# A change to a kernel

A Trainium2 kernel in raw Bass. Each change is traced through the code before it is run; then its result is given, and at the end why.

## The inputs

From the reference program:

~~~python
kernel_name = 'mk_conv_preact_d2_conv_nchw64_8ecc4f'
_drawn_inputs = setup_inputs
def setup_inputs(seed: int = 0):
    np.random.seed(seed)
    _w = jnp.asarray
    def _rec_inputs():
        import jax
        import jax.numpy as jnp
        _gk = jax.random.key(seed)
        x = -0.000125 + 0.9999 * jax.random.normal(jax.random.fold_in(_gk, 1), (8, 64, 256, 256), jnp.float32)
        return x
    x = _rec_inputs()
    def _L0_conv_setup():
        import jax, jax.numpy as jnp
        import numpy as np
        from jax import lax
        KERNEL = 3
        STRIDE = 1
        PADDING = 1
        DILATION = 1
        key = jax.random.key(seed)
        k1, k2, k3, k4, k5 = jax.random.split(key, 5)
        B, C, H, W = (8, 64, 256, 256)
        x = jax.random.normal(k1, (B, C, H, W), dtype=jnp.float32)
        depthwise_weights = jax.random.normal(k2, (C, 1, KERNEL, KERNEL), dtype=jnp.float32)
        pointwise_weights = jax.random.normal(k3, (C, C, 1, 1), dtype=jnp.float32)
        attention_weights = jax.random.normal(k4, (C, C), dtype=jnp.float32)
        global_attention_weight = jax.random.normal(k5, (C, C), dtype=jnp.float32)
        return {'x': x, 'depthwise_weights': depthwise_weights, 'pointwise_weights': pointwise_weights, 'attention_weights': attention_weights, 'global_attention_weight': global_attention_weight}
    _L0_conv_all = _L0_conv_setup()
    _L0_conv_in = {k: v for k, v in _L0_conv_all.items() if k in ('depthwise_weights', 'pointwise_weights', 'attention_weights', 'global_attention_weight', )}
    del _L0_conv_all
    def _L1_conv_setup():
        import jax, jax.numpy as jnp
        import numpy as np
        from jax import lax
        B, CIN, COUT, K, H, W = (32, 64, 64, 3, 160, 160)
        STRIDE, PAD = (1, 1)
        key = jax.random.key(seed)
        kx, kw = jax.random.split(key)
        x = jax.random.normal(kx, (B, CIN, H, W), dtype=jnp.float32)
        fan_in, fan_out = (CIN * K * K, COUT * K * K)
        std = float(np.sqrt(2.0 / (fan_in + fan_out)))
        w = jax.random.normal(kw, (COUT, CIN, K, K), dtype=jnp.float32) * std
        return {'x': x, 'w': w}
    _L1_conv_all = _L1_conv_setup()
    _L1_conv_in = {k: v for k, v in _L1_conv_all.items() if k in ('w', )}
    del _L1_conv_all
    return {
        "x": x,
        "L0_conv_depthwise_weights": _L0_conv_in["depthwise_weights"],
        "L0_conv_pointwise_weights": _L0_conv_in["pointwise_weights"],
        "L0_conv_attention_weights": _L0_conv_in["attention_weights"],
        "L0_conv_global_attention_weight": _L0_conv_in["global_attention_weight"],
        "L1_conv_w": _L1_conv_in["w"],
    }
def setup_inputs(seed=0):
    import zlib
    import numpy as np
    out = dict(_drawn_inputs(seed))
    spreads = {}
    factors = {}
    for name, (base, spread) in spreads.items():
        noise = np.random.default_rng([zlib.crc32(name.encode()), seed]).standard_normal(out[name].shape)
        drawn = base * np.exp(spread * noise) if base else spread * noise
        out[name] = jnp.asarray(drawn.astype(out[name].dtype))
    for name, factor in factors.items():
        out[name] = (out[name] * factor).astype(out[name].dtype)
    return out
~~~

## The kernel

This version passes the check below. Parts that the changes do not touch are left out, as marked.

~~~python
from contextlib import ExitStack
import concourse.bass as bass
import numpy as np
from concourse import mybir
F32 = mybir.dt.float32
F16 = mybir.dt.float16
I16 = mybir.dt.int16
I32 = mybir.dt.int32
ALU = mybir.AluOpType
ACT = mybir.ActivationFunctionType
AX = mybir.AxisListType
RMAX = bass.bass_isa.ReduceOp.max
ds = bass.ds
C = 64
G = 4
HOME = 9
LEAD = 6
DOUBLES = 8
NORMS = 8
SLOTS = 16
PIECES = 16
EPS = 1e-5
PACK = 1536.0
MAGIC = 12582912.0
XSCALE = 64.0
WEXP = 2.0 ** 14
class Chunk:
    def __init__(self, v, off):
        self.i = 4 * v + off
        self.par = off % 2
        self.q = off % 4
        self.half = 2 * v + off // 2
    def at(self, *numbers):
        return isinstance(self.i, int) and self.i in numbers
def conv_preact(nc, x, att, gatt, pwT, dw, w1T, w1n, ident, same_group, members, out):
    NB, _, H, W = x.shape
    NP = H // 2
    NC = NP // G
    NH = NC // 2
    NS = NC - HOME
    HW = W // 2
    PW = W + 2
    HPW = HW + 2
    CE = G * W
    NPIECE = NC // PIECES if NC % PIECES == 0 else 1
    NPIECES = NC // NPIECE
    assert NC == 32 and HOME % 2 == 1
    xv = x.rearrange("b c (s r) w -> b r c s w", r=2)
    ov = out.rearrange("b c (s r) w -> b r c s w", r=2)
    x4 = x.rearrange("b c (q s) w -> b c q (s w)", s=G)
    def place(par, i):
        if isinstance(i, int) and i < HOME:
            return (par * HOME + i) * CE
        return (i + HOME) * CE
    def taken(par, ch):
        at = place(par, ch.i)
        if ch.at(0):
            return [(at, 0, G + 1)]
        if ch.at(HOME - 1):
            return [(at + W, 1, G - 1), (place(par, HOME), G, 1)]
        if ch.at(NC - 1):
            return [(at + W, 1, G - 1)]
        return [(at + W, 1, G)]
    def kept(ch):
        if ch.at(0):
            return [(SLOTS - 1, 0, 1), (0, 1, G)]
        return [(G * ch.q, 1, G - 1 if ch.at(NC - 1) else G)]
    def buf(ch, j):
        return 2 * G - 1 if j == 0 else G * ch.par + j - 1
    STEPS = [(0, ())] + [(a, (2 * a - 2, 2 * a - 1)) for a in range(1, DOUBLES)]
    STEPS += [(a, (a + LEAD,)) for a in range(DOUBLES, NC - LEAD)] + [(a, ()) for a in range(NC - LEAD, NC)]
    LOOP = (4, 7)
    assert STEPS[4 * LOOP[0] - LEAD][1] == (4 * LOOP[0],)
    taken_at = [s for s in range(HOME, NC - LEAD) for _ in range(2 if s in (12, 14, 16, 18, 20, 22) else 1)]
    homes_at = {5: 26, 6: 26, 7: 27, 8: 27, 0: 27, 1: 28, 2: 28, 3: 28, 4: 29}
    begun_at = [3, 4, 4, 5, 5] + [s - 4 for s in taken_at[5:]]
    assert len(taken_at) == NS and all(begun_at[j] > taken_at[j - HOME] for j in range(HOME, NS))
    LOADS = [4 if k < NS % HOME else 3 for k in range(HOME)]
    class Part:
        def __init__(self, j=None, k=None):
            self.home = j is None
            self.place = k if self.home else j % HOME
            self.i = k if self.home else HOME + j
            self.turn = LOADS[self.place] - 1 if self.home else j // HOME
            self.j = j
    def parts_at(step):
        return ([Part(j=j) for j in range(NS) if taken_at[j] == step]
                + [Part(k=k) for k in homes_at if homes_at[k] == step])
    def begun(step):
        return ([Part(j=j) for j in range(NS) if begun_at[j] == step]
                + [Part(k=k) for k in homes_at if homes_at[k] - 3 == step])
    with ExitStack() as ctx:
        def sb(name, shape, dt):
            return ctx.enter_context(nc.sbuf_tensor(name, shape, dt))
        def sem(name):
            return ctx.enter_context(nc.semaphore(name))
        psA = ctx.enter_context(nc.psum_tensor("psA", [128, 2, CE], F32))
        psB = ctx.enter_context(nc.psum_tensor("psB", [128, 2, CE // 2], F32))
        psS = ctx.enter_context(nc.psum_tensor("psS", [128, 512], F32))
        ring = sb("ring", [128, (NC + HOME) * CE], F32)
        xc = sb("xc", [128, G + 1, W], F32)
        xn = sb("xn", [128, 2 * G, PW], F16)
        xh = sb("xh", [128, SLOTS, PW], F16)
        xl = sb("xl", [128, SLOTS, PW], F16)
        sg = sb("sg", [128, 2 * G, PW], F16)
# ... lines 106 to 113 left out
        small = sb("small", [C, 2, 4], F32)
        xflat = xc[:].rearrange("p a w -> p (a w)")
        W0f = xflat[:, 0:768].rearrange("p (d k m) -> p d k m", d=3, k=4)
        w0tf = sg[:].rearrange("p a w -> p (a w)").bitcast(F32)[:, 0:768]
# ... lines 118 to 121 left out
        attx, expd = (rflat[0:C, (9 + 2 * k) * C:(11 + 2 * k) * C].rearrange("p (a c) -> p a c", a=2)
                      for k in range(2))
        nflat = xn[:].rearrange("p a w -> p (a w)").bitcast(F32)
        pwt, idt, GT = (nflat[0:C, k * C:(k + 1) * C] for k in range(3))
        MT = nflat[:, 3 * C:4 * C]
# ... lines 127 to 134 left out
        columns = sb("columns", [128, 10], F32)
        magic, spare, early, mean0, rstd0, shift0, mean1, nmean1, osc, wmean = (columns[:, k:k + 1]
                                                                                for k in range(10))
        w_in = sem("w_in")
        piece_in = [sem(f"piece_in{p}") for p in range(NPIECES)]
        ld = [sem("ring_load_even"), sem("ring_load_odd")]
        ldp = [sem(f"place_load{k}") for k in range(HOME)]
        stored = [sem("store_even"), sem("store_odd")]
        chain = sem("vector_chain")
# ... lines 144 to 146 left out
        exps = sem("exps")
        w1sign = sem("w1sign")
        prep_mm = sem("weight_matmuls")
        mt_rdy = sem("mt_ready")
        w0_blocks = sem("w0_blocks")
        abs_rdy = sem("abs_ready")
        amax_rdy = sem("amax_ready")
        scale_rdy = sem("scale_ready")
        w0_rdy = sem("w0_ready")
        amax_all = sem("amax_all")
        w_rdy = sem("weights_ready")
        gt_rdy = sem("gt_ready")
        u_rdy = sem("u_ready")
        bn_done = sem("bn_done")
        bnr_done = sem("bn_of_ring_done")
        part_turns = sem("part_turns")
        load_turns = sem("load_turns")
        xc_rdy = sem("xc_ready")
        norm_rdy = sem("norm_ready")
        xn_rdy = sem("xhigh_plain_ready")
        xh_rdy = sem("xhigh_ready")
        xl_rdy = sem("xlow_ready")
        a_mm = sem("a_products")
        a_post = sem("a_added")
        straight_left = sem("straight_left_bank")
        cross_left = sem("crossing_left_bank")
        sign_left = sem("crossing_left_signs")
        bank_turns = sem("bank_turns")
        sum_rdy = sem("sum_ready")
        avg_rdy = sem("avg_ready")
        mean1_rdy = sem("mean1_ready")
        sg_rdy = sem("signs_ready")
        pk_rdy = sem("packed_ready")
        b_mm = sem("b_products")
        rnd_rdy = sem("rounded_ready")
        suma_rdy = sem("suma_ready")
        y_rdy = sem("y_ready")
        aggr_rdy = sem("aggr_ready")
        gath_rdy = sem("stats_gathered")
        var_rdy = sem("var_ready")
        sqrt_rdy = sem("sqrt_ready")
        LO, HI = (0, C), (C, 128)
        def ld_count(img, ch):
            return (img - 1) * (NS // 2 + ch.par) + ch.half - HOME // 2 + ch.par
        def norm_count(img, ch):
            if isinstance(img, int) and img == 0:
                return ch.i + 1
            return NC + (img - 1) * NORMS + ch.i + 1
        block = ctx.enter_context(nc.Block())
        @block.sync
        def _(sp):
            def load_chunk(img, ch, freed):
                n = ld_count(img, ch) - 1
                if not (isinstance(n, int) and n < 1) and not (ch.i < HOME + 2):
                    sp.wait_ge(ld[ch.par], 32 * n)
                sp.wait_ge(stored[ch.par], 32 * freed)
                at = place(img % 2, ch.i)
                for r in range(2):
                    sp.dma_start(ring[64 * r:64 * r + 64, ds(at, CE)],
                                 xv[img, r, :, ds(ch.i * G, G), :]).then_inc(ld[ch.par], 16)
            def load_part(img, part):
                at = place(img % 2, part.place)
                if part.turn == 0:
                    if not isinstance(img, int) or img > 1:
                        wait_stored(img - 2, Chunk(0, part.place))
                else:
                    last = part.place + HOME * (part.turn - 1)
                    sp.wait_ge(bn_done, (img - 1) * NS + last + 1)
                    sp.sem_inc(load_turns, 1)
                for r in range(2):
                    src = x4[img, :, ds(2 * part.i + r, 1), :]
                    if part.home:
                        src = xv[img, r, :, ds(part.i * G, G), :]
                    sp.dma_start(ring[64 * r:64 * r + 64, ds(at, CE)], src).then_inc(ldp[part.place], 16)
            def store_chunk(img, ch):
                sp.wait_ge(y_rdy, img * NC + ch.i + 1)
                n = img * NH + ch.half
                if not ch.at(0, 1):
                    sp.wait_ge(stored[ch.par], 32 * n)
                at = place(img % 2, ch.i)
                for r in range(2):
                    sp.dma_start(ov[img, r, :, ds(ch.i * G, G), :],
                                 ring[64 * r:64 * r + 64, ds(at, CE)]).then_inc(stored[ch.par], 16)
            def wait_stored(img, ch):
                sp.wait_ge(stored[ch.par], 32 * (img * NH + ch.half + 1))
            def load_piece(p):
                for r in range(2):
                    lo, hi = p * NPIECE, (p + 1) * NPIECE
                    for a, b in ((lo, min(hi, HOME)), (max(lo, HOME), hi)):
                        if a < b:
                            sp.dma_start(ring[64 * r:64 * r + 64, ds(place(0, a), (b - a) * CE)],
                                         xv[0, r, :, a * G:b * G, :]).then_inc(piece_in[p], 16)
            weights = ((attx[:, 0, :], att), (attx[:, 1, :], gatt), (pwt, pwT), (idt, ident),
                       (grp[:], same_group), (member[:], members), (dwt[0:C], dw), (dwt[C:128], dw),
                       (w1t[0:C], w1T), (w1t[C:128], w1T), (w1m[0:C, :], w1n), (w1m[C:128, :], w1n))
            for k, (dst, src) in enumerate(weights):
                sp.dma_start(dst, src).then_inc(w_in, 16)
                if k % 4 == 3:
                    load_piece(k // 4)
            for p in range(len(weights) // 4, NPIECES):
                load_piece(p)
            for j in range(NS):
# ... lines 249 to 251 left out
            def image(b, stats):
                for s in range(1, NC):
                    done = [Chunk(0, u) for u in STEPS[s - 1][1]]
                    for u in done:
                        store_chunk(b, u)
                    if stats:
                        for part in begun(s):
                            load_part(b + 2, part)
                    for u in done:
                        if u.i >= HOME:
                            load_chunk(b + 1, u, b * NH + u.half + 1)
# ... lines 263 to 270 left out
        def _(pool):
            for edge in (0, PW - 1):
                nc.gpsimd.memset(xh[:, :, edge:edge + 1], 0.0).then_inc(pz, 1)
                nc.gpsimd.memset(xl[:, :, edge:edge + 1], 0.0).then_inc(pz, 1)
            nc.gpsimd.memset(magic[:], MAGIC).then_inc(pz, 1)
            pool.wait_ge(amax_rdy, 1)
            nc.gpsimd.partition_all_reduce(wst[:, 1:2], wst[:, 0:1], 128, RMAX).then_inc(amax_all, 1)
            pool.wait_ge(w0_rdy, 2)
            nc.gpsimd.tensor_tensor(W0[:, 1], W0t, W0[:, 0], ALU.subtract).then_inc(w_rdy, 1)
            pool.wait_ge(w_rdy, 2)
            for edge in (0, PW - 1):
                nc.gpsimd.memset(sg[:, :, edge:edge + 1], 0.0).then_inc(pz, 1)
                nc.gpsimd.memset(xn[:, :, edge:edge + 1], 0.0).then_inc(pz, 1)
            def low_part(img, ch):
                n = img * NC + ch.i
                pool.wait_ge(xn_rdy, n + 1)
                for slot, j, rows in kept(ch):
                    k = buf(ch, j)
                    ins = nc.gpsimd.tensor_tensor(xl[:, slot:slot + rows, 1:W + 1], xc[:, j:j + rows],
                                                  xn[:, k:k + rows, 1:W + 1], ALU.subtract)
                ins.then_inc(xl_rdy, 1)
            def image(img):
                for i in range(4):
                    low_part(img, Chunk(0, i))
                with pool.Fori(1, NC // 4 - 1) as v:
                    for q in range(4):
                        low_part(img, Chunk(v, q))
                for i in range(NC - 4, NC):
                    low_part(img, Chunk(0, i))
            image(0)
            with pool.Fori(0, NB - 1) as b:
                image(b + 1)
        @block.scalar
        def _(act):
            for k in range(2):
                act.wait_ge(chain, 4)
                nc.scalar.activation(expd[:, k, :], attx[:, k, :], ACT.Exp, bias=small[:, k, 1:2],
                                     accum_out=small[:, k, 2:3]).then_inc(exps, 1)
            act.wait_ge(w_in, 16 * 12)
            nc.scalar.activation(w1s, w1t, ACT.Sign).then_inc(w1sign, 1)
            act.wait_ge(exps, 2)
            nc.scalar.activation(early[0:C, :], small[:, 1, 2:3], ACT.Sqrt)
            act.wait_ge(w1sign, 1)
            for (p0, p1), rows in ((LO, (1, 0, 2)), (HI, (2, 1, 0))):
                for k, dy in enumerate(rows):
                    ins = nc.scalar.activation(W1[p0:p1, :, k, :], w1s[p0:p1, 3 * dy:3 * dy + 3, :], ACT.Copy)
            ins.then_inc(w_rdy, 1)
            act.wait_ge(mt_rdy, 1)
            for (p0, p1), rows in ((LO, (2, 1, 1, 0)), (HI, (1, 0, 2, 1))):
                for k, dy in enumerate(rows):
                    for dx in range(3):
                        ins = nc.scalar.activation(W0f[p0:p1, dx, k, :], MT[p0:p1, :], ACT.Copy,
                                                   scale=dwt[p0:p1, 3 * dy + dx:3 * dy + dx + 1])
            ins.then_inc(w0_blocks, 1)
            act.wait_ge(w0_blocks, 1)
            nc.scalar.activation(W0t, W0f, ACT.Abs).then_inc(abs_rdy, 1)
            act.wait_ge(scale_rdy, 1)
            nc.scalar.activation(W0t, W0f, ACT.Copy, scale=wst[:, 5:6]).then_inc(w0_rdy, 1)
            nc.scalar.activation(W0[:, 0], W0f, ACT.Copy, scale=wst[:, 5:6]).then_inc(w0_rdy, 1)
            act.wait_ge(pz, 9)
            def slots_free(img, ch):
                n = img * NC + ch.i
                if not (isinstance(n, int) and n < 2):
                    act.wait_ge(a_mm, n - 1)
                    act.wait_ge(xl_rdy, n - 1)
            def high_part(img, ch):
                act.wait_ge(xc_rdy, norm_count(img, ch))
                slots_free(img, ch)
                for slot, j, rows in kept(ch):
                    k = buf(ch, j)
                    ins = nc.scalar.activation(xn[:, k:k + rows, 1:W + 1], xc[:, j:j + rows], ACT.Copy)
                ins.then_inc(xn_rdy, 1)
                for (i0, i1), (o0, o1) in ((LO, HI), (HI, LO)):
                    for slot, j, rows in kept(ch):
                        ins = nc.scalar.activation(xh[o0:o1, slot:slot + rows, 1:W + 1], xc[i0:i1, j:j + rows],
                                                   ACT.Copy)
                ins.then_inc(xh_rdy, 1)
            def normalised_parts(img, ch):
                n = img * NC + ch.i
                act.wait_ge(norm_rdy, img + 1)
                for c in (ch, ch.next):
                    if HOME <= c.i < NC:
                        act.wait_ge(ld[c.par], 32 * ld_count(img, c))
                slots_free(img, ch)
                act.wait_ge(xl_rdy, n)
                if ch.at(NORMS):
                    act.wait_ge(xh_rdy, n)
                (slot, j0, rows0), = kept(ch)
                for at, j, rows in taken(img % 2, ch):
                    nc.scalar.activation(xc[:, j:j + rows], ring[:, ds(at, rows * W)], ACT.Identity,
                                         bias=shift0[:, 0:1], scale=rstd0[:, 0:1])
                for at, j, rows in taken(img % 2, ch):
                    k = buf(ch, j)
                    ins = nc.scalar.activation(xn[:, k:k + rows, 1:W + 1], ring[:, ds(at, rows * W)], ACT.Identity,
                                               bias=shift0[:, 0:1], scale=rstd0[:, 0:1])
                ins.then_inc(xn_rdy, 1)
                for (i0, i1), (o0, o1) in ((LO, HI), (HI, LO)):
                    for at, j, rows in taken(img % 2, ch):
                        k = slot + j - j0
                        ins = nc.scalar.activation(xh[o0:o1, k:k + rows, 1:W + 1], ring[i0:i1, ds(at, rows * W)],
                                                   ACT.Identity, bias=shift0[i0:i1, 0:1], scale=rstd0[i0:i1, 0:1])
                ins.then_inc(xh_rdy, 1)
            def signs(img, ch):
                n = img * NC + ch.i
                if ch.at(0):
                    act.wait_ge(mean1_rdy, img + 1)
                else:
                    act.wait_ge(pk_rdy, n if ch.at(1) else n - 1)
                pieces = taken(img % 2, ch)
                if ch.at(0):
                    at = pieces[0][0]
                    pieces = [(at, 0, 1), (at + W, 1, G)]
                for at, j, rows in pieces:
                    k = buf(ch, j)
                    ins = nc.scalar.activation(sg[:, k:k + rows, 1:W + 1], ring[:, ds(at, rows * W)], ACT.Sign,
                                               bias=nmean1[:, 0:1])
                ins.then_inc(sg_rdy, 1)
            def round_b(img, ch):
                n = img * NC + ch.i
                act.wait_ge(b_mm, n + 1)
                if not ch.at(0, 1):
                    act.wait_ge(y_rdy, n - 1)
                nc.scalar.activation(rnd[:, ch.par], psB[:, ch.par], ACT.Identity, bias=magic[:, 0:1],
                                     scale=1.0 / PACK).then_inc(rnd_rdy, 1)
            def square_root(img):
                act.wait_ge(var_rdy, img + 1)
                nc.scalar.activation(st[:, 6:7], st[:, 5:6], ACT.Sqrt).then_inc(sqrt_rdy, 1)
            square_root(0)
            for i in range(4):
                high_part(0, Chunk(0, i))
            with act.Fori(1, NC // 4 - 1) as v:
                for q in range(4):
                    high_part(0, Chunk(v, q))
            for i in range(NC - 4, NC):
                high_part(0, Chunk(0, i))
            square_root(1)
            high_part(1, Chunk(0, 0))
            def chunk(i):
                ch = Chunk(0, i)
                ch.next = Chunk(0, i + 1)
                return ch
            def image(b, stats):
                high_part(b + 1, Chunk(0, 1))
                for u in STEPS[1][1]:
                    signs(b, Chunk(0, u))
                for s in range(1, NC):
                    if s < NC - 1:
                        for u in STEPS[s + 1][1]:
                            signs(b, Chunk(0, u))
                        if s + 1 < NORMS:
                            high_part(b + 1, Chunk(0, s + 1))
                        else:
                            normalised_parts(b + 1, chunk(s + 1))
                    for u in STEPS[s][1]:
                        round_b(b, Chunk(0, u))
                    if s == NC - 2 and stats:
                        square_root(b + 2)
                if stats:
                    high_part(b + 2, Chunk(0, 0))
            with act.Fori(0, NB - 2) as b:
                image(b, True)
            image(NB - 2, False)
            last = NB - 1
            signs(last, Chunk(0, 0))
            for u in range(4):
                signs(last, Chunk(0, u + 1))
                round_b(last, Chunk(0, u))
            with act.Fori(1, NC // 4 - 1) as v:
                for q in range(4):
                    signs(last, Chunk(v, q + 1))
                    round_b(last, Chunk(v, q))
            for u in range(NC - 4, NC):
                if u < NC - 1:
                    signs(last, Chunk(0, u + 1))
                round_b(last, Chunk(0, u))
        @block.tensor
        def _(pe):
# ... lines 448 to 453 left out
            def mean_average(count):
                pe.wait_ge(sum_rdy, count)
                pe.matmul(psS[:, 0:1], grp[:], st[:, 0:1], start=True, stop=True).then_inc(avg_rdy, 1)
            def gather_stats(img):
                pe.wait_ge(aggr_rdy, img + 1)
                pe.matmul(psS[:, 0:8], grp[:], aggr4[:].rearrange("p a k -> p (a k)"), start=True,
                          stop=True).then_inc(gath_rdy, 1)
            def columns(ch, first, pairs, width):
                slot = (G * ch.q + first - 1) % SLOTS
                cut = min(pairs, SLOTS - slot)
                out = [(slot, cut, 0, cut * width)]
                if cut < pairs:
                    out.append((0, pairs - cut, cut * width, pairs * width))
                return out
            def above_of(ch, g):
                if ch.at(0) and g == 0:
                    return [(SLOTS - 1, 1, W, 2 * W)]
                return columns(ch, 2 * g - 1, 2, W)
            def below_of(ch, g):
                below = columns(ch, 2 * g + 1, 2, W)
                if ch.at(NC - 1) and g == 1:
                    return [(below[0][0], 1, 0, W)]
                return below
            def piece(out0, src0, bank, weights, src, places, width, start, stop):
                for k, (slot, rows, c0, c1) in enumerate(places):
                    mm = pe.matmul(bank[out0:out0 + C, c0:c1], weights[src0:src0 + C, :],
                                   src[src0:src0 + C, slot:slot + rows, width[0]:width[0] + width[1]],
                                   start=start and k == 0, stop=stop and k + 1 == len(places))
                return mm
            def pair(cross, bank, src, dx, width, low, high, start, stop):
                piece(0, C if cross else 0, bank, low[0], src, low[1], (dx, width), start, stop)
                return piece(C, 0 if cross else C, bank, high[0], src, high[1], (dx, width), start, stop)
            def own(ch, g, part, dx, cross, start, stop=False):
                high = part < 2
                src = xh if high else xl
                at = columns(ch, 2 * g, 2, W)
                blk = 0 if high else 2
                wt = W0[:, part % 2, dx]
                return pair(cross, psA[:, ch.par, 2 * W * g:2 * W * g + 2 * W], src, dx, W,
                            (wt[:, blk, :], at), (wt[:, blk + 1, :], at), start, stop)
            def beside(ch, g, part, dx, stop=False):
                bank = psA[:, ch.par, 2 * W * g:2 * W * g + 2 * W]
                wt = W0[:, part % 2, dx]
                if part < 2:
                    return pair(False, bank, xh, dx, W, (wt[:, 3, :], above_of(ch, g)),
                                (wt[:, 2, :], below_of(ch, g)), False, stop)
                return pair(True, bank, xl, dx, W, (wt[:, 1, :], above_of(ch, g)),
                            (wt[:, 0, :], below_of(ch, g)), False, stop)
            def sign_own(ch, dx, cross, start, stop=False):
                at = columns(ch, 0, G, HW)
                return pair(cross, psB[:, ch.par], pk, dx, HW, (W1[:, dx, 0, :], at), (W1[:, dx, 1, :], at),
                            start, stop)
            def sign_beside(ch, dx):
                above = columns(ch, -1, G, HW)
                if ch.at(0):
                    above = [(SLOTS - 1, 1, HW, 2 * HW), (0, 2, 2 * HW, G * HW)]
                below = columns(ch, 1, G, HW)
                if ch.at(NC - 1):
                    below = [(below[0][0], G - 1, 0, (G - 1) * HW)]
                return pair(True, psB[:, ch.par], pk, dx, HW, (W1[:, dx, 2, :], above), (W1[:, dx, 2, :], below),
                            False, False)
            def bank_free(sem, count):
                pe.wait_ge(sem, count)
                pe.sem_inc(bank_turns, 1)
            def beside_plain(ch, dx):
                k = G * ch.par
                below = (k + 2, 2, 0, 2 * W) if not ch.at(NC - 1) else (k + 2, 1, 0, W)
                return pair(True, psA[:, ch.par, 2 * W:4 * W], xn, dx, W, (W0[:, 0, dx, 1, :], [(k, 2, 0, 2 * W)]),
                            (W0[:, 0, dx, 0, :], [below]), False, False)
# ... lines 523 to 560 left out
            def straight_signs(img, u, j):
                if j == 0:
                    bank_free(sign_left, img * NC + u.i + 1)
                mm = sign_own(u, j, False, False, j == 2)
                if j == 2:
                    mm.then_inc(b_mm, 1)
# ... lines 567 to 579 left out
            def layer0_begins(img, a):
                n = img * NC + a.i
                pe.wait_ge(xh_rdy, n + 1)
                if not (isinstance(n, int) and n < 2):
                    pe.wait_ge(a_post, n - 1)
                pe.sem_inc(bank_turns, 1)
            def step_alone(img, a, between=None):
                layer0_begins(img, a)
                for k in range(29):
                    if k < 13:
                        crossing_layer0(img, a, k, 1)
                    elif k >= 17:
                        crossing_layer0(img, a, k - 4, 1)
                    straight_layer0(img, a, k, 1)
                    if between is not None and k == 10:
                        between()
# ... lines 596 to 631 left out
            def step_signs(img, u):
                for k in range(6):
                    crossing_signs(img, u, k)
                for k in range(3):
                    straight_signs(img, u, k)
# ... lines 637 to 646 left out
            def steps(b, order, stats):
                for a, us in order:
                    if len(us) == 2:
                        step_two(b + 1, Chunk(0, a), Chunk(0, us[0]), Chunk(0, us[1]))
                    elif len(us) == 1:
                        step_one(b + 1, Chunk(0, a), Chunk(0, us[0]))
                    elif a == 0:
                        step_alone(b + 1, Chunk(0, a), lambda: mean_average(b + 1))
                    elif a == NC - 2 and stats:
                        step_alone(b + 1, Chunk(0, a), lambda: gather_stats(b + 2))
                    else:
                        step_alone(b + 1, Chunk(0, a))
            def image(b, stats):
                steps(b, STEPS[:4 * LOOP[0] - LEAD], False)
                with pe.Fori(*LOOP) as v:
                    for q in range(4):
                        step_one(b + 1, Chunk(v, q - LEAD), Chunk(v, q))
                steps(b, STEPS[4 * LOOP[1] - LEAD:], stats)
# ... lines 665 to 676 left out
        def _(dve):
            done = [0]
            def link(ins):
                done[0] += 1
                ins.then_inc(chain, 1)
                dve.wait_ge(chain, done[0])
            def bn_tuples(src, s):
                for g in range(CE // 512):
                    ins = nc.vector.bn_stats(bnt[:, ds(2 * s + g, 1), :].rearrange("p a s -> p (a s)"),
                                             src[:, 512 * g:512 * g + 512])
                return ins
            def stats_piece(p):
                lo, hi = p * NPIECE, (p + 1) * NPIECE
                dve.wait_ge(piece_in[p], 32 * (2 if lo < HOME < hi else 1))
                for i in range(lo, hi):
                    at = place(0, i)
                    ins = bn_tuples(ring[:, at:at + CE], i)
                return ins
            stats_piece(0)
            stats_piece(1)
            dve.wait_ge(w_in, 16 * 12)
            for k in range(2):
                link(nc.vector.reduce_max(small[:, k, 0:1], attx[:, k, :], AX.X))
                link(nc.vector.tensor_scalar(small[:, k, 1:2], small[:, k, 0:1], -1.0, None, ALU.mult))
            stats_piece(2)
            dve.wait_ge(exps, 2)
            for k in range(2):
                link(nc.vector.reciprocal(small[:, k, 3:4], small[:, k, 2:3]))
                ins = nc.vector.tensor_scalar(soft[:, k, :], expd[:, k, :], small[:, k, 3:4], None, ALU.mult)
            ins.then_inc(gt_rdy, 1)
            stats_piece(3)
            dve.wait_ge(prep_mm, 1)
            nc.vector.tensor_copy(GT, psS[0:C, 0:C])
            nc.vector.tensor_copy(U2[:, 0, :], psB[0:C, 0, 0:C])
            nc.vector.tensor_copy(U2[:, 1, :], psB[0:C, 0, 0:C]).then_inc(u_rdy, 1)
            stats_piece(4)
            dve.wait_ge(prep_mm, 2)
            nc.vector.tensor_copy(MT, psB[:, 1, 0:C]).then_inc(mt_rdy, 1)
            link(nc.vector.tensor_scalar(w1m, w1m, 1.0, -1.0, ALU.min, ALU.max))
# ... lines 716 to 719 left out
            stats_piece(6)
            dve.wait_ge(abs_rdy, 1)
            nc.vector.reduce_max(wst[:, 0:1], w0tf, AX.X).then_inc(amax_rdy, 1)
            stats_piece(7)
            dve.wait_ge(amax_all, 1)
            link(nc.vector.tensor_scalar(wst[:, 2:3], wst[:, 1:2], 1e-30, None, ALU.max))
            link(nc.vector.tensor_scalar(wst[:, 3:4].bitcast(I32), wst[:, 2:3].bitcast(I32), 0x7F800000, None,
# ... lines 727 to 732 left out
            class Steps:
                def __init__(self, sem, each, img, k=0):
                    self.sem, self.count = sem, img * each + k
                def link(self, ins):
                    self.count = self.count + 1
                    ins.then_inc(self.sem, 1)
                    dve.wait_ge(self.sem, self.count)
            STATS_STEPS = 14
            def take_part(img, part):
                at = place(img % 2, part.place)
                dve.wait_ge(ldp[part.place], 32 * ((img - 1) * LOADS[part.place] + part.turn + 1))
                dve.sem_inc(part_turns, 1)
                bn_tuples(ring[:, ds(at, CE)], part.i).then_inc(bnr_done if part.home else bn_done, 1)
            def stats_parts(img):
                steps = Steps(stats_chain, STATS_STEPS, img)
                if not (isinstance(img, int) and img == 0):
                    dve.wait_ge(bn_done, img * NS)
                    dve.wait_ge(bnr_done, img * HOME)
                nc.vector.memset(spare[:], 0.0)
                steps.link(nc.vector.bn_aggr(aggr[:], bnt[:].rearrange("p n s -> p (n s)")))
                nc.vector.tensor_scalar(aggr4[:, 0, :], member[:], aggr[:, 0:1], None, ALU.mult)
                nc.vector.tensor_scalar(aggr4[:, 1, :], member[:], aggr[:, 1:2], None,
                                        ALU.mult).then_inc(aggr_rdy, 1)
            def stats_of_group(img):
                dve.wait_ge(gath_rdy, img + 1)
                steps = Steps(stats_chain, STATS_STEPS, img, 1)
                steps.link(nc.vector.reduce_sum(st[:, 1:2], psS[:, 0:4], AX.X))
# ... lines 760 to 764 left out
                nc.vector.tensor_scalar(st[:, 5:6], st[:, 3:4], 0.25, EPS, ALU.mult, ALU.add).then_inc(var_rdy, 1)
                if not (isinstance(img, int) and img == 0):
                    dve.wait_ge(xh_rdy, img * NC)
                steps.link(nc.vector.tensor_copy(mean0[:], st[:, 2:3]))
                dve.wait_ge(sqrt_rdy, img + 1)
                steps.link(nc.vector.reciprocal(st[:, 7:8], st[:, 6:7]))
                steps.link(nc.vector.tensor_tensor(st[:, 8:9], st[:, 5:6], st[:, 7:8], ALU.mult))
                steps.link(nc.vector.tensor_tensor(st[:, 9:10], st[:, 8:9], st[:, 7:8], ALU.mult))
                steps.link(nc.vector.tensor_scalar(st[:, 10:11], st[:, 9:10], -0.5, 1.5, ALU.mult, ALU.add))
                steps.link(nc.vector.tensor_tensor(st[:, 11:12], st[:, 10:11], st[:, 7:8], ALU.mult))
                steps.link(nc.vector.tensor_scalar(rstd0[:], st[:, 11:12], XSCALE, None, ALU.mult))
                nc.vector.tensor_scalar(shift0[:], mean0[:], rstd0[:, 0:1], -1.0, ALU.mult,
                                        ALU.mult).then_inc(norm_rdy, 1)
            def sum_of_x1(img):
                dve.wait_ge(a_post, (img + 1) * NC)
                nc.vector.reduce_sum(st[:, 0:1], acc[:], AX.X).then_inc(sum_rdy, 1)
            def mean_of_x1(img):
                dve.wait_ge(avg_rdy, img + 1)
                steps = Steps(mean_chain, 1, img)
                steps.link(nc.vector.tensor_scalar(mean1[:], psS[:, 0:1], 1.0 / (4 * NP * W), None, ALU.mult))
                nc.vector.tensor_scalar(nmean1[:], mean1[:], -1.0, None, ALU.mult).then_inc(mean1_rdy, 1)
            def normalise(img, ch):
                n = img * NC + ch.i
                if not (isinstance(n, int) and n < 1):
                    dve.wait_ge(xh_rdy, n)
                    dve.wait_ge(xl_rdy, n)
                for at, j, rows in taken(img % 2, ch):
                    ins = nc.vector.tensor_scalar(xc[:, j:j + rows], ring[:, ds(at, rows * W)], mean0[:, 0:1],
                                                  rstd0[:, 0:1], ALU.subtract, ALU.mult)
                ins.then_inc(xc_rdy, 1)
            def add_layer0(img, ch):
                dve.wait_ge(a_mm, img * NC + ch.i + 1)
                here = ring[:, ds(place(img % 2, ch.i), CE)]
                nc.vector.scalar_tensor_tensor(out=here, in0=psA[:, ch.par, :], scalar=osc[:, 0:1], in1=here,
                                               op0=ALU.mult, op1=ALU.add,
                                               accum_out=acc[:, ds(ch.i, 1)]).then_inc(a_post, 1)
            def pack(img, ch):
                n = img * NC + ch.i
                if not ch.at(0, 1, 2):
                    dve.wait_ge(b_mm, n - 2)
                dve.wait_ge(sg_rdy, n + 1)
                for slot, j, rows in kept(ch):
                    k = buf(ch, j)
                    ins = nc.vector.scalar_tensor_tensor(out=pk[:, slot:slot + rows], in0=sg[:, k:k + rows, HW:PW],
                                                         scalar=PACK, in1=sg[:, k:k + rows, 0:HPW], op0=ALU.mult,
                                                         op1=ALU.add)
                ins.then_inc(pk_rdy, 1)
            def add_layer1(img, ch):
                n = img * NC + ch.i
                here = ring[:, ds(place(img % 2, ch.i), CE)].rearrange("p (s w) -> p s w", s=G)
                if not ch.at(0):
                    dve.wait_ge(y_rdy, n)
                dve.wait_ge(rnd_rdy, n + 1)
                sumb = rnd[:, ch.par].bitcast(I16)[:, :, 0:2 * HW:2]
                nc.vector.scalar_tensor_tensor(out=here[:, :, HW:W], in0=sumb, scalar=wmean[:, 0:1],
                                               in1=here[:, :, HW:W], op0=ALU.mult, op1=ALU.add)
                nc.vector.scalar_tensor_tensor(out=rnd[:, ch.par], in0=sumb, scalar=-PACK,
                                               in1=psB[:, ch.par, 0:G * HW].rearrange("p (s w) -> p s w", s=G),
                                               op0=ALU.mult, op1=ALU.add).then_inc(suma_rdy, 1)
                dve.wait_ge(suma_rdy, n + 1)
                nc.vector.scalar_tensor_tensor(out=here[:, :, 0:HW], in0=rnd[:, ch.par], scalar=wmean[:, 0:1],
                                               in1=here[:, :, 0:HW], op0=ALU.mult,
                                               op1=ALU.add).then_inc(y_rdy, 1)
            def chunk(i, v=0):
                ch = Chunk(v, i)
                ch.next = Chunk(v, i + 1)
                return ch
            link(ins)
            stats_parts(0)
            stats_of_group(0)
            dve.wait_ge(w_rdy, 2)
            parts = [Part(j=j) for j in range(NS)] + [Part(k=k) for k in homes_at]
            normalise(0, chunk(0))
            for i in range(NC):
                if i > 0:
                    add_layer0(0, chunk(i - 1))
                if i < NC - 1:
                    normalise(0, chunk(i + 1))
                else:
                    normalise(1, chunk(0))
                if i < NC - 2:
                    for part in parts[i:i + 1] if i < NC - 5 else parts[2 * i - NC + 5:2 * i - NC + 7]:
                        take_part(1, part)
                if i == NC - 3:
                    stats_parts(1)
                if i == NC - 2:
                    stats_of_group(1)
            def image(b, stats):
                add_layer0(b, chunk(NC - 1))
                sum_of_x1(b)
                normalise(b + 1, chunk(1))
                mean_of_x1(b)
                for u in STEPS[1][1]:
                    pack(b, chunk(u))
                for s in range(1, NC):
                    add_layer0(b + 1, chunk(s - 1))
                    if s + 1 < NORMS:
                        normalise(b + 1, chunk(s + 1))
                    if s == NC - 1 and stats:
                        normalise(b + 2, chunk(0))
                    for u in STEPS[s - 1][1]:
                        add_layer1(b, chunk(u))
                    if s < NC - 1:
                        for u in STEPS[s + 1][1]:
                            pack(b, chunk(u))
                    if stats:
                        for part in parts_at(s):
                            take_part(b + 2, part)
                        if s == NC - 3:
                            stats_parts(b + 2)
                        if s == NC - 2:
                            stats_of_group(b + 2)
            with dve.Fori(0, NB - 2) as b:
                image(b, True)
            image(NB - 2, False)
            last = NB - 1
            add_layer0(last, chunk(NC - 1))
            sum_of_x1(last)
            mean_of_x1(last)
            pack(last, chunk(0))
            for u in range(8):
                pack(last, chunk(u + 1))
                add_layer1(last, chunk(u))
            with dve.Fori(2, NC // 4 - 1) as v:
                for q in range(4):
                    pack(last, chunk(q + 1, v))
                    add_layer1(last, chunk(q, v))
            for u in range(NC - 4, NC):
                if u < NC - 1:
                    pack(last, chunk(u + 1))
                add_layer1(last, chunk(u))
def kernel(x, L0_conv_depthwise_weights, L0_conv_pointwise_weights, L0_conv_attention_weights,
           L0_conv_global_attention_weight, L1_conv_w):
# ... lines 898 to 915 left out
    args = [nc.dram_tensor(k, v.shape, F32, kind="ExternalInput").ap() for k, v in arrays.items()]
    out = nc.dram_tensor("out_y", arrays["in_x"].shape, F32, kind="ExternalOutput").ap()
# ... lines 918 to 921 left out
~~~

## The check

Each version is built for the chip and then run in the instruction-level simulator with its race detector on. The run must end, and the outputs must be finite and agree with the reference within bounds. A version can fail by a data race, a semaphore race, a deadlock, NaN or inf, wrong values, a read of memory that it has not written, or a refusal by the build. The simulator fills memory that was never written with NaN and refuses most reads of bytes that still belong to an earlier tile.

## Change 1, to the kernel above

~~~diff
--- before.py
+++ after.py
@@ -16,7 +16,7 @@
 HOME = 9
 LEAD = 6
 DOUBLES = 8
-NORMS = 8
+NORMS = 1
 SLOTS = 16
 PIECES = 16
 EPS = 1e-5
~~~

### Trace

1. There is one hunk: the constant `NORMS` goes from 8 to 1. It is read by `norm_count` (the threshold on `xc_rdy`), by `if ch.at(NORMS)` in `normalised_parts` (a wait on `xh_rdy`), and by `if s + 1 < NORMS` in the scalar and vector `image` functions. The buffers concerned are `xc`, `xn`, `xh`, `xl` and `ring`. No shape, bank or allocation changes.

2. Which chunks go which way? `STEPS` uses `DOUBLES`, so the step order stands. In the scalar `image`, `high_part(b + 1, Chunk(0, 1))` is unconditional; for s = 1, `s + 1 < NORMS` is 2 < 1, so chunk 2 and all later chunks take `normalised_parts`. The vector `image` runs `normalise(b + 1, chunk(1))` unconditionally, then none in the loop except `normalise(b + 2, chunk(0))` at s = 31. Both engines therefore agree on the set: chunks 0 and 1 through the vector engine, 2 to 31 through the scalar engine.

3. Are chunks 2 to 7 legal in `normalised_parts`? `kept(chunk 2)` is `[(8, 1, 4)]`, one piece, so the unpacking works. `taken` gives one piece of four rows in the home area, and chunk 3's first row lies directly behind. `ld` is waited only for `HOME <= c.i`. The home loads of image b+1 are covered otherwise: `take_part` waits `ldp`, `stats_parts` waits `bn_done` and `bnr_done`, and `norm_rdy` follows, which `normalised_parts` awaits. The raw rows are read before `add_layer0` rewrites them, because that waits `a_mm`, and `layer0_begins` waits `xh_rdy` at n + 1. No fault here.

4. Does the `xc_rdy` count still match? Image 0 makes 32 increments, chunks 0 to 31. Then `normalise(1, chunk(0))` makes 33. In image b = 0, `normalise(1, chunk(1))` makes 34 and `normalise(2, chunk(0))` at s = 31 makes 35. So there are two increments per later image, while `return NC + (img - 1) * NORMS + ch.i + 1` advances by one per image.
   Image 1, chunk 0: 32 + 0 + 1 = 33, right. Image 1, chunk 1: 34, right. Image 2, chunk 0: 32 + 1 + 1 = 34, one short of 35. Image 2, chunk 1: 35, where the real value is 36. Image 7, chunk 0: 32 + 6 + 1 = 39, where the real value is 45.

5. Could another wait order `high_part(2, chunk 0)` behind its producer? At the end of scalar `image(0, True)`, s = 30 runs `square_root(2)`, which waits `var_rdy` at 3. Step s = 31 emits nothing, since `STEPS[31][1]` is empty. Then `high_part` waits `xc_rdy` at 34 (met since the image's start) and `slots_free` with n = 64: `a_mm` at 63 and `xl_rdy` at 63.
   On the vector side, `var_rdy` is incremented inside `stats_of_group(2)`; after it come the wait on `sqrt_rdy`, the `rstd0` and `shift0` chain, `add_layer0(1, chunk(30))` (waiting `a_mm` at 63), and only then `normalise(2, chunk(0))`, which waits `xh_rdy` and `xl_rdy` at 64 and writes `xc` rows 0 to 4.
   None of the scalar waits implies that write. `high_part` does not wait `norm_rdy`. Thus the scalar copies from `xc[:, j:j + rows]` into `xn` and `xh` are unordered with the vector write of the same rows. They can see chunk 31 of image 1 instead. Lines of `stats_of_group` are partly left out, but its printed increment of `var_rdy` precedes the sqrt wait and hence the write.

6. What of `if ch.at(NORMS): act.wait_ge(xh_rdy, n)`? `ch.at(1)` never holds inside `normalised_parts`, whose first chunk is now 2. At chunk 2, `high_part` of chunk 1 has read `xc` for `xh`, and the next scalar writes go to `xc` rows 1 to 4 with no `xh_rdy` wait; only `xl_rdy` is awaited, covering the Pool reader. The queue is FIFO in issue, and whether this same-engine write-after-read counts as a race is not needed for the verdict.

7. Could the low thresholds hang anything? They are lower than the counts reached, so they pass. The waits on `xh_rdy` and `xl_rdy` count one per chunk on either path, so totals stay 32 per image. `xc_rdy` has one incrementing engine, in order, so no mixed increments meet a wait.

8. Weighing: the undercounted `xc_rdy` wait of step 5 leaves a read and a write of `xc` unordered on every schedule from image 2 on, and the possible scalar write-after-read at chunk 2 is the same class. Stale values and wrong outputs would follow, but the unordered access comes first. The forecast is a data race on `xc`.

Verdict before the run: it fails with a data race (chance of passing: 3 in 100).

### Result

The version failed with a data race.

~~~text
RaceCondition: Single-core race (core 0)
WRITE(xc) without proper synchronization with prior op READ(xc) which is Activation instruction #339, but this WRITE is only synchronized with Activation instructions through #338.
Prior Instruction I-3328 : ACT Activation wait:S[xlow_ready]>=R[Activation_tmp_3324] out=[dt.float16@xn_set+1807:[[2064, 128], [1, 256]]] in=[dt.float32@xc_set:[[1280, 128], [1, 256]], 0, 1, 0] func=ActivationFunctionType.Copy 
Current Instruction I-15013 : DVE TensorScalarPtr wait:S[xlow_ready]>=R[DVE_tmp_14974] out=[dt.float32@xc_set:[[1280, 128], [1, 1280]]] in=[dt.float32@ring_set:R[DVE_tmp_14401][[41984, 128], [1, 1280]], dt.float32@columns_set+3:[[10, 128], [1, 1]], dt.float32@columns_set+4:[[10, 128], [1, 1]]] op0=AluOpType.subtract reverse0=False op1=AluOpType.mult reverse1=False apply_transpose=False is_tensor_scalar_addr=False is_scalar_tensor_tensor=False is_tensor_tensor_scan=False negate_second_output=False  update:S[xc_ready]++1
~~~

## Trying a fix

Steps 4 and 5 found it: Activation #339 is `high_part(2, Chunk(0, 0))` reading `xc` row 0 early; I-15013 is `normalise(2, chunk(0))`, ordered only through #338. Chunk 1's hard-coded increment needs removing: moving it to `normalised_parts` honours `NORMS = 1` and also restores step 6's `xh_rdy` wait.

~~~diff
--- before.py
+++ after.py
@@ -411,5 +411,5 @@
                 return ch
             def image(b, stats):
-                high_part(b + 1, Chunk(0, 1))
+                normalised_parts(b + 1, chunk(1))
                 for u in STEPS[1][1]:
                     signs(b, Chunk(0, u))
@@ -853,5 +853,4 @@
                 add_layer0(b, chunk(NC - 1))
                 sum_of_x1(b)
-                normalise(b + 1, chunk(1))
                 mean_of_x1(b)
                 for u in STEPS[1][1]:
~~~

Each later image now makes one `xc_rdy` increment: image 1 reaches 33 and image 2 reaches 34, as `norm_count` says. Chunk 1 has one kept piece and lies in home space, and `if ch.at(NORMS)` holds there, so `xh_rdy` guards the overwritten `xc`. The new risk is an ordering that chunk 1's removed wait gave; `norm_rdy`, `a_mm` and `xl_rdy` cover the printed accesses. Left-out lines keep some doubt. Chance of passing: 88 in 100.

The patched version passed the check.

The run confirms that one `xc_rdy` increment per later image agrees with `norm_count`; it was not run on a chip. The patch cures the fault and keeps `NORMS = 1`. It gives up chunk 1's normalisation on the vector engine. "Chunk 1's hard-coded increment needs removing" goes too far: by the same count, a `norm_count` that adds two per later image would also match with `NORMS = 1`, untried. The `if s + 1 < NORMS` branches are dead in both `image` functions, as they already were under change 1.

## Why change 1 failed

Where one engine makes the increments in order, a threshold by itself guards a read only if it counts every increment up to the producer's own. The slip comes from `normalise(b + 1, chunk(1))`, which runs whatever `NORMS` is, so any value below 2 miscounts. With `NORMS = 8` both sides counted 41 for image 2, chunk 0.

A chip could be harmed too: the engines synchronise only through semaphores, so the scalar engine could copy old `xc` data (not run).

The trace in hindsight. The forecast was right, and by the real cause. Step 4 decided it with 34 against 35; step 5 showed that no other scalar wait implies the write. Step 5's "They can see chunk 31 of image 1 instead" is too broad: chunk 31 writes `xc` rows 1 to 3 only, so an early copy finds image 1's chunk 0 in row 0 and what chunk 30 wrote in row 4. Step 6's "only `xl_rdy` is awaited" is false: `norm_rdy` and `a_mm` at n - 1 are awaited too, though neither covers chunk 1's `xh` copies. Step 8 puts the scalar write after a scalar read at chunk 2 in the same class; at image 1 that write comes before the reported read and was not reported, so the checker likely accepts it and the class is not the same. In the patched version the first such write is at chunk 1, behind the `xh_rdy` wait. Step 5's left-out lines of `stats_of_group` did not matter.

To carry over. When a constant feeds both a semaphore threshold and a loop bound or branch that decides the increments, recount the increments of one pass at the new value, including calls that run unconditionally, and compare their running total with the threshold of each later pass.
